# A change to a kernel

A Trainium2 kernel in raw Bass. Each change is traced through the code before it is run; then its result is given, and at the end why.

## The inputs

The reference program's inputs, by name, type and shape:

~~~text
dense_ctx: float32 [512, 16]
ids: int32 [512, 39]
tbl_0: float32 [12500, 32]
tbl_1: float32 [125000, 32]
tbl_2: float32 [1000, 32]
tbl_3: float32 [12500, 32]
tbl_4: float32 [12500, 32]
tbl_5: float32 [125000, 32]
tbl_6: float32 [1000, 32]
tbl_7: float32 [1250, 32]
tbl_8: float32 [125000, 32]
tbl_9: float32 [1000, 32]
tbl_10: float32 [1250, 32]
tbl_11: float32 [125000, 32]
tbl_12: float32 [12500, 32]
tbl_13: float32 [125000, 32]
tbl_14: float32 [12500, 32]
tbl_15: float32 [1000, 32]
tbl_16: float32 [1250, 32]
tbl_17: float32 [125000, 32]
tbl_18: float32 [1000, 32]
tbl_19: float32 [12500, 32]
tbl_20: float32 [1250, 32]
tbl_21: float32 [12500, 32]
tbl_22: float32 [1250, 32]
tbl_23: float32 [1000, 32]
tbl_24: float32 [1000, 32]
tbl_25: float32 [1000, 32]
tbl_26: float32 [12500, 32]
tbl_27: float32 [1000, 32]
tbl_28: float32 [12500, 32]
tbl_29: float32 [12500, 32]
tbl_30: float32 [1000, 32]
tbl_31: float32 [1000, 32]
tbl_32: float32 [12500, 32]
tbl_33: float32 [1250, 32]
tbl_34: float32 [1250, 32]
tbl_35: float32 [12500, 32]
tbl_36: float32 [12500, 32]
tbl_37: float32 [1000, 32]
tbl_38: float32 [12500, 32]
W_top1: float32 [757, 512]
b_top1: float32 [512]
W_top2: float32 [512, 256]
b_top2: float32 [256]
W_top3: float32 [256, 1]
L0_rec_w: float32 [32, 741, 32]
~~~

## The kernel

This version passes the check below.

~~~python
from contextlib import ExitStack
import numpy as np
import concourse.bass as bass
from concourse import mybir
ALU = mybir.AluOpType
ACT = mybir.ActivationFunctionType
BF16 = mybir.dt.bfloat16
F16 = mybir.dt.float16
F32 = mybir.dt.float32
F32R = mybir.dt.float32r
I32 = mybir.dt.int32
P = 128
F = 39
K = 32
B = 512
NCHUNK = B // P
G = P // K
NBLK = -(-F // G)
NDENSE = 16
H1, H2 = 512, 256
M1, M2 = H1 // P, H2 // P
TABLE_ROWS = [12500, 125000, 1000, 12500, 12500, 125000, 1000, 1250, 125000, 1000, 1250, 125000, 12500,
              125000, 12500, 1000, 1250, 125000, 1000, 12500, 1250, 12500, 1250, 1000, 1000, 1000, 12500,
              1000, 12500, 12500, 1000, 1000, 12500, 1250, 1250, 12500, 12500, 1000, 12500]
NHOT = 2
HOT_ROWS = 1000
NSLICE = 8
HP = HOT_ROWS // NSLICE
HOT_BUFS = 3
HOT_FIELDS = [f for f in range(F) if TABLE_ROWS[f] == HOT_ROWS][:G * NHOT]
ORDER = HOT_FIELDS + [f for f in range(F) if f not in HOT_FIELDS]
GROUP = 3
XSLOTS = 4
WCHUNK = 14
WSLOTS = 2
ZTILES = P // G
ZM = ZTILES // G
def in_block(J):
    return min(G, F - G * J)
def make_schedule():
    groups = []
    for J in range(NBLK):
        n = in_block(J)
        src = [G * J + r for r in range(n)]
        every = list(range(G))
        whole = J - J % GROUP
        for s in src:
            for I0 in range(0, whole, GROUP):
                groups.append((J, I0, GROUP, [[(s, every)]] * GROUP))
        for I in range(whole, J):
            groups.append((J, I, 1, [[(s, every)] for s in src[:GROUP]]))
        if n > GROUP and J > whole:
            groups.append((J, whole, J - whole, [[(src[GROUP], every)]] * (J - whole)))
        s = src
        if n == 4:
            groups.append((J, J, 1, [[(s[2], [0]), (s[0], [1]), (s[1], [2, 3])], [(s[3], [0, 2])]]))
        else:
            groups.append((J, J, 1, [[(s[2], [0]), (s[0], [1]), (s[1], [2])]]))
    return groups
GROUPS = make_schedule()
NGROUP = len(GROUPS)
TILE_BASE = [0]
PASS_BASE = [0]
for _g in GROUPS:
    TILE_BASE.append(TILE_BASE[-1] + len(_g[3]))
    PASS_BASE.append(PASS_BASE[-1] + sum(len(t) for t in _g[3]))
NTILE, NPASS = TILE_BASE[-1], PASS_BASE[-1]
NZ = -(-NTILE // ZTILES)
NWCHUNK = -(-NPASS // WCHUNK)
WCOLS = WCHUNK * P
NWCOL = -(-NWCHUNK // G)
GROUP_OF_TILE = [g for g in range(NGROUP) for _ in GROUPS[g][3]]
LAST_GROUP = [max(g for g in range(NGROUP) if GROUPS[g][0] == J) for J in range(NBLK)]
FIRST_GROUP = [min(g for g in range(NGROUP) if GROUPS[g][0] == J) for J in range(NBLK)]
EARLY_Z = 3
TURN_SPACE = 2
SEL_LAG = 2
def plan():
    steps, done, early, at, long = [], 0, None, 0, 0
    def sums(upto, exact):
        nonlocal done, early
        end = TILE_BASE[upto + 1] if upto >= 0 else 0
        while done < end and (exact or end - done >= G - done % G):
            n = min(G - done % G, end - done)
            steps.append(("sums", done, n))
            done += n
            if done % ZTILES == 0 or done == NTILE:
                zb = (done - 1) // ZTILES
                steps.append(("z", zb, sum(s[0] == "sums" for s in steps)))
                if zb == EARLY_Z - 1:
                    early = 0
    def turn(J):
        return [("keep", J), ("halve", J)] + [("lift", J, 0), ("lift", J, 1)]
    half = NSLICE // 2
    steps += [("split", 0, 0), ("split", 0, 1), ("ids", 0), ("split", 1, 0), ("look", 0, 0, half), ("w", 0),
              ("look", 0, half, NSLICE), ("split", 1, 1), ("ids", 1), ("keep", 0), ("look", 1, 0, half),
              ("halve", 0), ("look", 1, half, NSLICE), ("lift", 0, 0), ("lift", 0, 1), ("keep", 1), ("w", 1),
              ("halve", 1), ("tiles", 0), ("halve", 2), ("lift", 1, 0), ("keep", 2), ("lift", 1, 1), ("w", 2)]
    for J in range(1, NBLK):
        n = LAST_GROUP[J] + 1 - FIRST_GROUP[J]
        coming = turn(J + 1) if J + 1 < NBLK else []
        if J == 1:
            coming = coming[2:]
        space = max(1, min(TURN_SPACE, n // max(1, len(coming))))
        for g in range(FIRST_GROUP[J], LAST_GROUP[J] + 1):
            left = LAST_GROUP[J] - g + 1
            while coming and left <= space * len(coming):
                steps.append(coming.pop(0))
            if early is not None and early < M1 - 1 and (at > 0 or left > space * len(coming) + EARLY_Z):
                steps.append(("early", early, at))
                at += 1
                if at > EARLY_Z:
                    early, at = early + 1, 0
            elif J == NBLK - 1 and long < NZ and (long == 0 or ("z", long - 1) in [s[:2] for s in steps]):
                steps.append(("long", long))
                long += 1
            steps.append(("tiles", g))
            sums(g - SEL_LAG, False)
            sums(g - XSLOTS + 1, True)
        if J == 2:
            steps.append(("w", 3))
    sums(NGROUP - 2, True)
    steps += [("early", m, k) for m in range(early, M1 - 1) for k in range(EARLY_Z + 1)]
    steps += [("long", k) for k in range(long, NZ)]
    steps += [("late", m, zb) for m in range(M1 - 1) for zb in range(EARLY_Z, NZ - 1)]
    sums(NGROUP - 1, True)
    return steps
PLAN = plan()
LAST_FIRST = [M1 - 1] + list(range(M1 - 1))
assert NGROUP % 2 == 0
SPLITS = [s[1:] for s in PLAN if s[0] == "split"]
def pair_of(a, b):
    i, j = min(a, b), max(a, b)
    return i * (2 * F - i - 1) // 2 + (j - i - 1)
def lay_out_weights(w, W_top1):
    wst = np.zeros((NWCOL, G, K, WCHUNK, G, K), w.dtype)
    w1 = np.zeros((NZ * P, H1), W_top1.dtype)
    n = 0
    for g, (J, I0, nI, tiles) in enumerate(GROUPS):
        for i, tile in enumerate(tiles):
            I = I0 + i if nI > 1 else I0
            t = TILE_BASE[g] + i
            for src, rows in tile:
                c, at = n // WCHUNK, n % WCHUNK
                for r in rows:
                    a, b = ORDER[src], ORDER[G * I + r]
                    block = w[:, pair_of(a, b), :]
                    wst[c // G, c % G, :, at, r, :] = block if a > b else block.T
                    z = (t // ZTILES) * P + (t % G) * K + (t % ZTILES // G) * G + r
                    w1[z] = W_top1[pair_of(a, b)]
                n += 1
    return wst.reshape(NWCOL, P, WCOLS), w1
def dlrm_tower(nc, tables, ids, hot_ids, dense_t, wst, w1, w1d, w2, columns, y):
    with ExitStack() as ctx:
        def sb(name, shape, dt=F32):
            return ctx.enter_context(nc.sbuf_tensor(name, shape, dt))
        def sem(name):
            return ctx.enter_context(nc.semaphore(name))
        ids_sb = sb("ids_sb", [P, NCHUNK * F], I32)
        ident = sb("ident", [P, P])
        sel = sb("sel", [P, ZM, K])
        gathered = sb("gathered", [P, 2, NCHUNK, P])
        eT = sb("eT", [P, NBLK, B])
        halves = sb("halves", [P, 2, NCHUNK, G, 2, K])
        stack = sb("stack", [P, 2, G, B])
        w_lo = sb("w_lo", [P, NWCOL, WCOLS])
        w_hi = sb("w_hi", [P, NWCOL, WCOLS])
        wring = sb("wring", [P, WSLOTS, WCHUNK, P])
        prod = sb("prod", [P, XSLOTS, GROUP, B])
        hot = sb("hot", [P, HOT_BUFS, G, B], BF16)
        slice_rows = sb("slice_rows", [P, NSLICE])
        slice_rows_int = sb("slice_rows_int", [P, NSLICE], I32)
        columns_sb = sb("columns_sb", [P, M1 + 2 * M2])
        b1_sb = columns_sb[:, 0:M1]
        b2_sb = columns_sb[:, M1:M1 + M2]
        w3_sb = columns_sb[:, M1 + M2:]
        y_sb = sb("y_sb", [1, B])
        room = sb("room", [P, (NZ + M1 - 1) * B])
        z_sb = room[:, 0:NZ * B].rearrange("p (k b) -> p k b", k=NZ)
        h_early = room[:, NZ * B:].rearrange("p (k b) -> p k b", k=M1 - 1)
        ntab = NSLICE * K
        part_cols = G * NHOT * ntab // 2
        parts = [room[:, part_cols * i:part_cols * i + part_cols].bitcast(BF16)
                 .rearrange("p (f c) -> p f c", f=G * NHOT) for i in range(3)]
        mlp = sb("mlp", [P, NZ * H1 + M1 * H2 + H1 + B])
        w1_sb = mlp[:, 0:NZ * H1].rearrange("p (k n) -> p k n", k=NZ)
        at = NZ * H1
        w2_sb = mlp[:, at:at + M1 * H2].rearrange("p (k n) -> p k n", k=M1)
        at += M1 * H2
        w1d_sb = mlp[0:NDENSE, at:at + H1]
        dense_sb = mlp[0:NDENSE, at + H1:at + H1 + B]
        tab = mlp[:, 0:G * NHOT * ntab].rearrange("p (f c) -> p f c", f=G * NHOT)
        ids_half = [mlp[:, NZ * H1 + G * B // 2 * i:NZ * H1 + G * B // 2 * (i + 1)].bitcast(F16)
                    .rearrange("p (f b) -> p f b", f=G) for i in range(2)]
        ids_wide = [eT[:, NBLK - G * (i + 1):NBLK - G * i, :].bitcast(I32) for i in range(2)]
        h1_sum = [prod[:, 0, m, :] if m < GROUP else prod[:, 1, 0, :] for m in range(M1)]
        h1_sb = [prod[:, 2, m, :] if m < GROUP else prod[:, 1, 1, :] for m in range(M1)]
        h2_sb = [prod[:, 3, m, :] for m in range(M2)]
        t_ps = [ctx.enter_context(nc.psum_tensor(f"t_ps{i}", [P, GROUP, B], F32)) for i in range(2)]
        z_ps = ctx.enter_context(nc.psum_tensor("z_ps", [P, B], F32))
        side_ps = ctx.enter_context(nc.psum_tensor("side_ps", [P, B], F32))
        h1_ps = [t_ps[0][:, 0, :], t_ps[0][:, 1, :], t_ps[0][:, 2, :], side_ps[:, :]]
        h2_ps = [t_ps[1][:, 1, :], t_ps[1][:, 2, :]]
        y_ps = z_ps[0:1, :]
        look_ps = [t_ps[1][:, J, :] for J in range(NHOT)]
        def lift_ps(J, i):
            return z_ps if J < NHOT and i == 1 else side_ps
        ids_in = sem("ids_in")
        ids_wide_in = [sem(f"ids_wide_in{J}") for J in range(NHOT)]
        tab_in = [sem(f"tab_in{J}") for J in range(NHOT)]
        w_in = [sem(f"w_in{c}") for c in range(NWCOL)]
        mlp_in = sem("mlp_in")
        consts_zero = sem("consts_zero")
        consts_made = sem("consts_made")
        pad_zeroed = sem("pad_zeroed")
        rows_numbered = sem("rows_numbered")
        rows_made = sem("rows_made")
        ids_half_made = sem("ids_half_made")
        part_made = sem("part_made")
        rest_made = sem("rest_made")
        hot_made = sem("hot_made")
        hot_used = sem("hot_used")
        rows_in = [sem(f"rows_in{J}") for J in range(NBLK)]
        turned = sem("turned")
        turned_back = sem("turned_back")
        eT_made = sem("eT_made")
        hi_made = sem("hi_made")
        lo_made = sem("lo_made")
        lifted = sem("lifted")
        stack_made = sem("stack_made")
        w_hi_made = sem("w_hi_made")
        w_lo_made = sem("w_lo_made")
        wring_in = [sem(f"wring_in{i}") for i in range(WSLOTS)]
        tiles_made = sem("tiles_made")
        multiplied = sem("multiplied")
        summed = sem("summed")
        z_kept = sem("z_kept")
        early_made = sem("early_made")
        early_kept = sem("early_kept")
        h1_made = sem("h1_made")
        h1_added = sem("h1_added")
        h1_kept = sem("h1_kept")
        h2_made = sem("h2_made")
        h2_kept = sem("h2_kept")
        y_made = sem("y_made")
        y_kept = sem("y_kept")
        y_out = sem("y_out")
        mlp_loads = [(w1_sb, w1.rearrange("(k p) n -> p k n", p=P)),
                     (w2_sb, w2.rearrange("(k p) n -> p k n", p=P)),
                     (w1d_sb, w1d), (dense_sb, dense_t), (columns_sb[:, :], columns)]
        sums = [s for s in PLAN if s[0] == "sums"]
        sums_through = [next(i + 1 for i, s in enumerate(sums) if s[1] + s[2] >= TILE_BASE[g + 1])
                        for g in range(NGROUP)]
        chunk_last_group = [next(g for g in range(NGROUP)
                                 if PASS_BASE[g + 1] >= min(NPASS, (c + 1) * WCHUNK))
                            for c in range(NWCHUNK)]
        block = ctx.enter_context(nc.Block())
        @block.sync
        def _(sp):
            def load_hot(J):
                for f in range(G * J, G * J + G):
                    sp.dma_start(tab[0:HP, f, :], tables[ORDER[f]].rearrange("(p c) d -> p (c d)", c=NSLICE))\
                        .then_inc(tab_in[J], 16)
                sp.dma_start(ids_wide[J % 2], hot_ids[J:J + 1, :, :].broadcast_to([P, G, B]))\
                    .then_inc(ids_wide_in[J], 16)
            def load_w(c):
                sp.dma_start(w_lo[:, c, :], wst[c, :, :]).then_inc(w_in[c], 16)
            def fill_ring(c):
                sp.wait_ge(w_hi_made, c // G + 1)
                sp.wait_ge(w_lo_made, c // G + 1)
                if c >= WSLOTS:
                    sp.wait_ge(tiles_made, chunk_last_group[c - WSLOTS] + 1)
                q = K * (c % G)
                for i, part in enumerate((w_hi, w_hi, w_lo, w_lo)):
                    sp.dma_start(wring[K * i:K * i + K, c % WSLOTS, :, :].rearrange("p a b -> p (a b)"),
                                 part[q:q + K, c // G, :]).then_inc(wring_in[c % WSLOTS], 16)
            sp.dma_start(ids_sb[:, :], ids).then_inc(ids_in, 16)
            load_hot(0)
            for J in range(1, NHOT):
                load_hot(J)
            for c in range(NWCOL):
                load_w(c)
            fill_ring(0)
            fill_ring(1)
            sp.wait_ge(rest_made, 2 * NHOT)
            sp.wait_ge(part_made, 2 * NHOT)
            sp.wait_ge(hot_made, NHOT * NSLICE)
            for dst, src in mlp_loads:
                sp.dma_start(dst, src).then_inc(mlp_in, 16)
            for c in range(WSLOTS, NWCHUNK):
                fill_ring(c)
            sp.wait_ge(y_kept, 1)
            sp.dma_start(y.rearrange("b o -> o b"), y_sb[:, :]).then_inc(y_out, 16)
            sp.wait_ge(y_out, 16)
        @block.gpsimd
        def _(pool):
            pool.memset(ident[:, :], 0.0).then_inc(consts_zero, 1)
            pool.memset(sel[:, :, :], 1.0).then_inc(consts_zero, 1)
            pool.iota(slice_rows_int[:, :], pattern=[[1, NSLICE]], base=0,
                      channel_multiplier=NSLICE).then_inc(rows_numbered, 1)
            pool.wait_ge(consts_zero, 2)
            pool.affine_select(out=ident[:, :], in_=ident[:, :], compare_op=ALU.not_equal, fill=1.0, base=0,
                               pattern=[[-1, P]], channel_multiplier=1).then_inc(consts_made, 1)
            pool.affine_select(out=sel[:, :, :], in_=sel[:, :, :], compare_op=ALU.is_ge, fill=0.0, base=0,
                               pattern=[[P, ZM], [-K, K]], channel_multiplier=1).then_inc(consts_made, 1)
            pool.wait_ge(consts_made, 2)
            pool.affine_select(out=sel[:, :, :], in_=sel[:, :, :], compare_op=ALU.is_ge, fill=0.0, base=K - 1,
                               pattern=[[-P, ZM], [K, K]], channel_multiplier=-1).then_inc(consts_made, 1)
            pool.wait_ge(ids_in, 16)
            for J in range(NHOT, NBLK):
                if J >= NHOT + 2:
                    pool.wait_ge(turned, J - 2 - NHOT + 1)
                    pool.wait_ge(lo_made, J - 2 + 1)
                for r in range(in_block(J)):
                    f = ORDER[G * J + r]
                    for b in range(NCHUNK):
                        pool.indirect_dma_start(
                            gathered[:, J % 2, b, K * r:K * r + K], None, tables[f],
                            bass.IndirectOffsetOnAxis(ap=ids_sb[:, F * b + f:F * b + f + 1], axis=0),
                        ).then_inc(rows_in[J], 16)
        @block.scalar
        def _(act):
            act.wait_ge(rows_numbered, 1)
            act.activation(slice_rows[:, :], slice_rows_int[:, :], ACT.Copy).then_inc(rows_made, 1)
            looked_up = 0
            for step in PLAN:
                if step[0] == "w":
                    c = step[1]
                    act.wait_ge(w_in[c], 16)
                    act.activation(w_hi[:, c, :].bitcast(F32R), w_lo[:, c, :], ACT.Copy).then_inc(w_hi_made, 1)
                elif step[0] == "ids":
                    J = step[1]
                    act.wait_ge(ids_wide_in[J], 16)
                    if J >= 2:
                        act.wait_ge(hot_made, NSLICE * (J - 1))
                    act.activation(ids_half[J % 2], ids_wide[J % 2], ACT.Copy).then_inc(ids_half_made, 1)
                elif step[0] == "split":
                    J, i = step[1:]
                    of = slice(G * J, G * J + G)
                    if i == 0:
                        act.wait_ge(tab_in[J], 16 * G)
                    else:
                        act.wait_ge(rest_made, SPLITS.index((J, 0)) + 1)
                    act.activation(parts[i][0:HP, of, :], tab[0:HP, of, :], ACT.Copy).then_inc(part_made, 1)
                elif step[0] == "keep":
                    J = step[1]
                    n = K * in_block(J)
                    if J < NHOT:
                        act.wait_ge(hot_used, NSLICE * (J + 1))
                        if J == 0:
                            act.wait_ge(ids_half_made, 2)
                        act.activation(eT[:, J, :], look_ps[J], ACT.Copy).then_inc(eT_made, 1)
                    else:
                        act.wait_ge(turned, J - NHOT + 1)
                        act.activation(eT[0:n, J, :], side_ps[0:n, :], ACT.Copy).then_inc(eT_made, 1)
                elif step[0] == "halve":
                    J = step[1]
                    n = in_block(J)
                    if J >= 2:
                        act.wait_ge(lifted, 2 * (J - 1))
                    if J < NHOT:
                        act.wait_ge(turned_back, J + 1)
                        src = side_ps[:, :].rearrange("p (s r k) -> p s r k", s=NCHUNK, r=G)
                    else:
                        act.wait_ge(rows_in[J], 16 * n * NCHUNK)
                        src = gathered[:, J % 2, :, 0:K * n].rearrange("p s (r k) -> p s r k", k=K)
                    act.activation(halves[:, J % 2, :, 0:n, 0, :].bitcast(F32R), src,
                                   ACT.Copy).then_inc(hi_made, 1)
                elif step[0] == "lift":
                    J, i = step[1:]
                    act.wait_ge(lifted, 2 * J + i + 1)
                    if J >= 2 and i == 0:
                        act.wait_ge(tiles_made, LAST_GROUP[J - 2] + 1)
                    for r in range(2 * i, min(2 * i + 2, in_block(J))):
                        at = P // 2 * (r % 2)
                        for to in (0, P // 2):
                            ins = act.activation(stack[to:to + P // 2, J % 2, r, :].bitcast(F32R),
                                                 lift_ps(J, i)[at:at + P // 2, :], ACT.Copy)
                    ins.then_inc(stack_made, 1)
                elif step[0] == "z":
                    act.wait_ge(summed, step[2])
                    act.activation(z_sb[:, step[1], :], z_ps[:, :], ACT.Copy).then_inc(z_kept, 1)
                elif step[0] == "early" and step[2] == EARLY_Z:
                    m = step[1]
                    if m == 0:
                        act.wait_ge(mlp_in, 16 * len(mlp_loads))
                    act.wait_ge(early_made, m + 1)
                    act.activation(h_early[:, m, :], side_ps[:, :], ACT.Identity,
                                   bias=b1_sb[:, m:m + 1]).then_inc(early_kept, 1)
            act.wait_ge(h1_made, 1)
            act.wait_ge(summed, len(sums))
            act.activation(h1_sb[M1 - 1], h1_ps[M1 - 1], ACT.Relu, bias=b1_sb[:, M1 - 1:M1]).then_inc(h1_kept, 1)
            for m in range(M1 - 1):
                act.wait_ge(h1_added, m + 1)
                act.activation(h1_sb[m], h1_sum[m], ACT.Relu).then_inc(h1_kept, 1)
            for m in range(M2):
                act.wait_ge(h2_made, m + 1)
                act.activation(h2_sb[m], h2_ps[m], ACT.Relu, bias=b2_sb[:, m:m + 1]).then_inc(h2_kept, 1)
            act.wait_ge(y_made, 1)
            act.activation(y_sb[:, :], y_ps, ACT.Copy).then_inc(y_kept, 1)
        @block.vector
        def _(dve):
            for step in PLAN:
                if step[0] == "w":
                    c = step[1]
                    dve.wait_ge(w_hi_made, c + 1)
                    dve.tensor_tensor(w_lo[:, c, :].bitcast(F32R), w_lo[:, c, :], w_hi[:, c, :],
                                      ALU.subtract).then_inc(w_lo_made, 1)
                elif step[0] == "split":
                    J, i = step[1:]
                    of = slice(G * J, G * J + G)
                    dve.wait_ge(part_made, SPLITS.index((J, i)) + 1)
                    if i == 1:
                        dve.wait_ge(rest_made, SPLITS.index((J, 0)) + 1)
                    rest = tab[0:HP, of, :]
                    dve.tensor_tensor(parts[2][0:HP, of, :] if i else rest, rest, parts[i][0:HP, of, :],
                                      ALU.subtract).then_inc(rest_made, 1)
                elif step[0] == "look":
                    J, c0, c1 = step[1:]
                    if c0 == 0:
                        dve.wait_ge(rows_made, 1)
                        dve.wait_ge(ids_half_made, J + 1)
                    for c in range(c0, c1):
                        n = NSLICE * J + c
                        if n >= HOT_BUFS:
                            dve.wait_ge(hot_used, n - HOT_BUFS + 1)
                        dve.tensor_scalar(hot[0:HP, n % HOT_BUFS, :, :], ids_half[J % 2][0:HP, :, :],
                                          slice_rows[0:HP, c:c + 1], None, ALU.is_equal).then_inc(hot_made, 1)
                elif step[0] == "keep" and step[1] == NBLK - 1:
                    dve.memset(eT[K * in_block(NBLK - 1):P, NBLK - 1, :], 0.0).then_inc(pad_zeroed, 1)
                    dve.wait_ge(pad_zeroed, 1)
                elif step[0] == "halve":
                    J = step[1]
                    n = in_block(J)
                    dve.wait_ge(hi_made, J + 1)
                    if J < NHOT:
                        src = side_ps[:, :].rearrange("p (s r k) -> p s r k", s=NCHUNK, r=G)
                    else:
                        src = gathered[:, J % 2, :, 0:K * n].rearrange("p s (r k) -> p s r k", k=K)
                    dve.tensor_tensor(halves[:, J % 2, :, 0:n, 1, :].bitcast(F32R), src,
                                      halves[:, J % 2, :, 0:n, 0, :], ALU.subtract).then_inc(lo_made, 1)
                elif step[0] == "tiles":
                    g = step[1]
                    J, I0, nI, tiles = GROUPS[g]
                    n = len(tiles)
                    dve.wait_ge(tiles_made, g + 1)
                    if g == FIRST_GROUP[J]:
                        dve.wait_ge(eT_made, J + 1)
                    if g >= XSLOTS:
                        dve.wait_ge(summed, sums_through[g - XSLOTS])
                    if nI > 1:
                        field = eT[:, I0:I0 + n, :]
                    else:
                        field = eT[:, I0:I0 + 1, :].broadcast_to([P, n, B])
                    dve.tensor_tensor(prod[:, g % XSLOTS, 0:n, :], t_ps[g % 2][:, 0:n, :], field,
                                      ALU.mult).then_inc(multiplied, 1)
            for m in range(M1 - 1):
                dve.wait_ge(h1_made, m + 2)
                dve.wait_ge(early_kept, m + 1)
                if m == 0:
                    dve.wait_ge(summed, len(sums))
                dve.tensor_tensor(h1_sum[m], h1_ps[m], h_early[:, m, :], ALU.add).then_inc(h1_added, 1)
        @block.tensor
        def _(pe):
            passes = 0
            side_used = []
            def side_free():
                if side_used:
                    pe.wait_ge(*side_used[-1])
            for step in PLAN:
                if step[0] == "look":
                    J, c0, c1 = step[1:]
                    if c0 == 0:
                        pe.wait_ge(rest_made, SPLITS.index((J, 1)) + 1)
                    for c in range(c0, c1):
                        n = NSLICE * J + c
                        pe.wait_ge(hot_made, n + 1)
                        for i in range(3):
                            for r in range(G):
                                mm = pe.matmul(look_ps[J][K * r:K * r + K, :],
                                               parts[i][0:HP, G * J + r, K * c:K * c + K],
                                               hot[0:HP, n % HOT_BUFS, r, :],
                                               start=(c == 0 and i == 0), stop=(c == NSLICE - 1 and i == 2))
                        mm.then_inc(hot_used, 1)
                elif step[0] == "keep" and step[1] >= NHOT:
                    J = step[1]
                    n = K * in_block(J)
                    pe.wait_ge(rows_in[J], 16 * in_block(J) * NCHUNK)
                    side_free()
                    for b in range(NCHUNK):
                        mm = pe.transpose(side_ps[0:n, P * b:P * b + P], gathered[:, J % 2, b, 0:n], ident[:, :])
                    mm.then_inc(turned, 1)
                    side_used.append((eT_made, J + 1))
                elif step[0] == "halve" and step[1] < NHOT:
                    J = step[1]
                    pe.wait_ge(consts_made, 3)
                    pe.wait_ge(eT_made, J + 1)
                    side_free()
                    for b in range(NCHUNK):
                        mm = pe.transpose(side_ps[:, P * b:P * b + P], eT[:, J, P * b:P * b + P], ident[:, :])
                    mm.then_inc(turned_back, 1)
                    side_used.append((lo_made, J + 1))
                elif step[0] == "lift":
                    J, i = step[1:]
                    n = min(2, in_block(J) - 2 * i)
                    if i == 0:
                        pe.wait_ge(lo_made, J + 1)
                    if lift_ps(J, i) is side_ps:
                        side_free()
                        side_used.append((stack_made, 2 * J + i + 1))
                    elif J > 0:
                        pe.wait_ge(stack_made, 2 * J)
                    for b in range(NCHUNK):
                        mm = pe.transpose(lift_ps(J, i)[0:2 * K * n, P * b:P * b + P],
                                          halves[:, J % 2, b, 2 * i:2 * i + n, :, :]
                                          .rearrange("p r i k -> p (r i k)"), ident[:, :])
                    mm.then_inc(lifted, 1)
                elif step[0] == "tiles":
                    g = step[1]
                    J, I0, nI, tiles = GROUPS[g]
                    if g == FIRST_GROUP[J]:
                        pe.wait_ge(stack_made, 2 * J + 2)
                    if g == 1:
                        pe.wait_ge(eT_made, NHOT)
                    if g >= 2:
                        pe.wait_ge(multiplied, g - 1)
                    for i, tile in enumerate(tiles):
                        for k, (src, _) in enumerate(tile):
                            c = passes // WCHUNK
                            if passes % WCHUNK == 0:
                                pe.wait_ge(wring_in[c % WSLOTS], 16 * G * (c // WSLOTS + 1))
                            mm = pe.matmul(t_ps[g % 2][:, i, :],
                                           wring[:, c % WSLOTS, passes % WCHUNK, :].bitcast(F32R),
                                           stack[:, J % 2, src - G * J, :].bitcast(F32R),
                                           start=(k == 0), stop=(k == len(tile) - 1))
                            passes += 1
                    mm.then_inc(tiles_made, 1)
                elif step[0] == "sums":
                    for t in range(step[1], step[1] + step[2]):
                        g = GROUP_OF_TILE[t]
                        u = t % ZTILES
                        if t == step[1] or g != GROUP_OF_TILE[t - 1]:
                            pe.wait_ge(multiplied, g + 1)
                        if t == 0:
                            pe.wait_ge(stack_made, 2 * NHOT)
                        elif u == 0:
                            pe.wait_ge(z_kept, t // ZTILES)
                        mm = pe.matmul(z_ps[K * (u % G):K * (u % G) + K, :], sel[:, u // G, :],
                                       prod[:, g % XSLOTS, t - TILE_BASE[g], :],
                                       start=(u < G), stop=(u >= ZTILES - G or t >= NTILE - G))
                    mm.then_inc(summed, 1)
                elif step[0] == "early":
                    m, k = step[1:]
                    cols = slice(P * m, P * m + P)
                    if k == 0:
                        if m == 0:
                            pe.wait_ge(mlp_in, 16 * len(mlp_loads))
                        side_free()
                        pe.matmul(side_ps[:, :], w1d_sb[:, cols], dense_sb[:, :], start=True, stop=False)
                    else:
                        if m == 0:
                            pe.wait_ge(z_kept, k)
                        mm = pe.matmul(side_ps[:, :], w1_sb[:, k - 1, cols], z_sb[:, k - 1, :],
                                       start=False, stop=(k == EARLY_Z))
                        if k == EARLY_Z:
                            mm.then_inc(early_made, 1)
                            side_used.append((early_kept, m + 1))
                elif step[0] == "long":
                    k = step[1]
                    cols = slice(H1 - P, H1)
                    if k == 0:
                        side_free()
                        pe.matmul(side_ps[:, :], w1d_sb[:, cols], dense_sb[:, :], start=True, stop=False)
                    else:
                        pe.wait_ge(z_kept, k)
                        pe.matmul(side_ps[:, :], w1_sb[:, k - 1, cols], z_sb[:, k - 1, :], start=False, stop=False)
                elif step[0] == "late":
                    m, zb = step[1:]
                    if m == 0:
                        pe.wait_ge(z_kept, zb + 1)
                        pe.wait_ge(multiplied, NGROUP - 1)
                    pe.matmul(h1_ps[m], w1_sb[:, zb, P * m:P * m + P], z_sb[:, zb, :],
                              start=(zb == EARLY_Z), stop=False)
            for i, m in enumerate(LAST_FIRST):
                if i == 0:
                    pe.wait_ge(z_kept, NZ)
                pe.matmul(h1_ps[m], w1_sb[:, NZ - 1, P * m:P * m + P], z_sb[:, NZ - 1, :],
                          start=False, stop=True).then_inc(h1_made, 1)
            for i, k in enumerate(LAST_FIRST):
                pe.wait_ge(h1_kept, i + 1)
                if i == 0:
                    pe.wait_ge(multiplied, NGROUP)
                for m in range(M2):
                    mm = pe.matmul(h2_ps[m], w2_sb[:, k, P * m:P * m + P], h1_sb[k],
                                   start=(i == 0), stop=(i == M1 - 1))
                    if i == M1 - 1:
                        mm.then_inc(h2_made, 1)
            for k in range(M2):
                pe.wait_ge(h2_kept, k + 1)
                mm = pe.matmul(y_ps, w3_sb[:, k:k + 1], h2_sb[k], start=(k == 0), stop=(k == M2 - 1))
            mm.then_inc(y_made, 1)
def kernel(**inputs):
    import concourse.bacc as bacc
    from concourse.bass_utils import run_bass_kernel_spmd
    a = {k: np.asarray(v) for k, v in inputs.items()}
    wst, w1 = lay_out_weights(a["L0_rec_w"], a["W_top1"])
    arrays = {f"tbl_{f}": np.ascontiguousarray(a[f"tbl_{f}"]) for f in range(F)}
    arrays["ids"] = np.ascontiguousarray(a["ids"].reshape(NCHUNK, P, F).transpose(1, 0, 2).reshape(P, -1))
    arrays["hot_ids"] = np.ascontiguousarray(a["ids"].T[HOT_FIELDS].reshape(NHOT, G, B))
    arrays["dense_t"] = np.ascontiguousarray(a["dense_ctx"].T)
    arrays["wst"], arrays["w1"] = wst, w1
    arrays["w1d"] = np.ascontiguousarray(a["W_top1"][F * (F - 1) // 2:])
    arrays["w2"] = np.ascontiguousarray(a["W_top2"])
    arrays["columns"] = np.concatenate(
        [a[n].reshape(-1, P).T for n in ("b_top1", "b_top2", "W_top3")], axis=1)
    nc = bacc.Bacc("TRN2", target_bir_lowering=False, num_devices=1)
    ap = {name: nc.dram_tensor(name, v.shape, mybir.dt.from_np(v.dtype), kind="ExternalInput").ap()
          for name, v in arrays.items()}
    y = nc.dram_tensor("y", (B, 1), F32, kind="ExternalOutput").ap()
    dlrm_tower(nc, [ap[f"tbl_{f}"] for f in range(F)],
               *(ap[n] for n in ("ids", "hot_ids", "dense_t", "wst", "w1", "w1d", "w2", "columns")), y)
    r = run_bass_kernel_spmd(nc, [arrays], core_ids=[0])
    return r.results[0]["y"]
~~~

## The check

Each version is built for the chip and then run in the instruction-level simulator with its race detector on. The run must end, and the outputs must be finite and agree with the reference within bounds. A version can fail by a data race, a semaphore race, a deadlock, NaN or inf, wrong values, a read of memory that it has not written, or a refusal by the build. The simulator fills memory that was never written with NaN and refuses most reads of bytes that still belong to an earlier tile. The race detector takes semaphore waits and drains, with what follows from them, as order. Queue order serves between TensorE's matmuls and transposes, except in the row-tile case below; on another engine it does not order a compute instruction's write after an earlier compute instruction's read, whatever the distance. It also counts as data races, when nothing orders them, two engines on one PSUM bank and 32-partition quadrant, reads included; two matmuls from different row tiles of one tiling mode into one bank and quadrant; and two Pool instructions in which different Q7 cores both read or both write the same 16 partitions, the cores being counted from each operand's start partition. A wait on an engine's compute instruction covers its earlier compute instructions. Most reads of SBUF or PSUM bytes last written under another tensor's name are refused, padding included.

## Change 1, to the kernel above

~~~diff
--- before.py
+++ after.py
@@ -27,6 +27,9 @@
 NSLICE = 8
 HP = HOT_ROWS // NSLICE
 HOT_BUFS = 3
+GATHER_BUFS = 3
+STACKS = 3
+HELPED = 3
 HOT_FIELDS = [f for f in range(F) if TABLE_ROWS[f] == HOT_ROWS][:G * NHOT]
 ORDER = HOT_FIELDS + [f for f in range(F) if f not in HOT_FIELDS]
 GROUP = 3
@@ -92,10 +95,10 @@
     def turn(J):
         return [("keep", J), ("halve", J)] + [("lift", J, 0), ("lift", J, 1)]
     half = NSLICE // 2
-    steps += [("split", 0, 0), ("split", 0, 1), ("ids", 0), ("split", 1, 0), ("look", 0, 0, half), ("w", 0),
-              ("look", 0, half, NSLICE), ("split", 1, 1), ("ids", 1), ("keep", 0), ("look", 1, 0, half),
-              ("halve", 0), ("look", 1, half, NSLICE), ("lift", 0, 0), ("lift", 0, 1), ("keep", 1), ("w", 1),
-              ("halve", 1), ("tiles", 0), ("halve", 2), ("lift", 1, 0), ("keep", 2), ("lift", 1, 1), ("w", 2)]
+    steps += [("split", 0, 0), ("split", 0, 1), ("ids", 0), ("split", 1, 0), ("look", 0, 0, NSLICE),
+              ("split", 1, 1), ("ids", 1), ("keep", 0), ("look", 1, 0, half), ("w", 0), ("halve", 0),
+              ("look", 1, half, NSLICE), ("lift", 0, 0), ("lift", 0, 1), ("keep", 2), ("keep", 1), ("halve", 1),
+              ("tiles", 0), ("lift", 1, 0), ("lift", 1, 1), ("halve", 2)]
     for J in range(1, NBLK):
         n = LAST_GROUP[J] + 1 - FIRST_GROUP[J]
         coming = turn(J + 1) if J + 1 < NBLK else []
@@ -117,8 +120,7 @@
             steps.append(("tiles", g))
             sums(g - SEL_LAG, False)
             sums(g - XSLOTS + 1, True)
-        if J == 2:
-            steps.append(("w", 3))
+        steps += {2: [("w", 1)], 3: [("w", 2), ("w", 3)]}.get(J, [])
     sums(NGROUP - 2, True)
     steps += [("early", m, k) for m in range(early, M1 - 1) for k in range(EARLY_Z + 1)]
     steps += [("long", k) for k in range(long, NZ)]
@@ -128,6 +130,9 @@
 PLAN = plan()
 LAST_FIRST = [M1 - 1] + list(range(M1 - 1))
 assert NGROUP % 2 == 0
+HALVES = [s[1] for s in PLAN if s[0] == "halve"]
+KEEPS = [s[1] for s in PLAN if s[0] == "keep"]
+LIFTS = [s[1:] for s in PLAN if s[0] == "lift"]
 SPLITS = [s[1:] for s in PLAN if s[0] == "split"]
 def pair_of(a, b):
     i, j = min(a, b), max(a, b)
@@ -159,15 +164,14 @@
         ids_sb = sb("ids_sb", [P, NCHUNK * F], I32)
         ident = sb("ident", [P, P])
         sel = sb("sel", [P, ZM, K])
-        gathered = sb("gathered", [P, 2, NCHUNK, P])
+        gathered = sb("gathered", [P, GATHER_BUFS, NCHUNK, P])
         eT = sb("eT", [P, NBLK, B])
         halves = sb("halves", [P, 2, NCHUNK, G, 2, K])
-        stack = sb("stack", [P, 2, G, B])
+        stack = sb("stack", [P, STACKS, G, B])
         w_lo = sb("w_lo", [P, NWCOL, WCOLS])
         w_hi = sb("w_hi", [P, NWCOL, WCOLS])
         wring = sb("wring", [P, WSLOTS, WCHUNK, P])
         prod = sb("prod", [P, XSLOTS, GROUP, B])
-        hot = sb("hot", [P, HOT_BUFS, G, B], BF16)
         slice_rows = sb("slice_rows", [P, NSLICE])
         slice_rows_int = sb("slice_rows_int", [P, NSLICE], I32)
         columns_sb = sb("columns_sb", [P, M1 + 2 * M2])
@@ -192,6 +196,9 @@
         tab = mlp[:, 0:G * NHOT * ntab].rearrange("p (f c) -> p f c", f=G * NHOT)
         ids_half = [mlp[:, NZ * H1 + G * B // 2 * i:NZ * H1 + G * B // 2 * (i + 1)].bitcast(F16)
                     .rearrange("p (f b) -> p f b", f=G) for i in range(2)]
+        hot = [sb("hot", [P, G, B], BF16)] + [
+            of[:, n:n + G * B // 2].bitcast(BF16).rearrange("p (f b) -> p f b", f=G)
+            for of, n in ((room, 3 * part_cols), (mlp, G * NHOT * ntab))]
         ids_wide = [eT[:, NBLK - G * (i + 1):NBLK - G * i, :].bitcast(I32) for i in range(2)]
         h1_sum = [prod[:, 0, m, :] if m < GROUP else prod[:, 1, 0, :] for m in range(M1)]
         h1_sb = [prod[:, 2, m, :] if m < GROUP else prod[:, 1, 1, :] for m in range(M1)]
@@ -228,6 +235,7 @@
         lo_made = sem("lo_made")
         lifted = sem("lifted")
         stack_made = sem("stack_made")
+        stack_helped = sem("stack_helped")
         w_hi_made = sem("w_hi_made")
         w_lo_made = sem("w_lo_made")
         wring_in = [sem(f"wring_in{i}") for i in range(WSLOTS)]
@@ -284,7 +292,7 @@
             fill_ring(1)
             sp.wait_ge(rest_made, 2 * NHOT)
             sp.wait_ge(part_made, 2 * NHOT)
-            sp.wait_ge(hot_made, NHOT * NSLICE)
+            sp.wait_ge(hot_used, NHOT * NSLICE)
             for dst, src in mlp_loads:
                 sp.dma_start(dst, src).then_inc(mlp_in, 16)
             for c in range(WSLOTS, NWCHUNK):
@@ -308,14 +316,14 @@
                                pattern=[[-P, ZM], [K, K]], channel_multiplier=-1).then_inc(consts_made, 1)
             pool.wait_ge(ids_in, 16)
             for J in range(NHOT, NBLK):
-                if J >= NHOT + 2:
-                    pool.wait_ge(turned, J - 2 - NHOT + 1)
-                    pool.wait_ge(lo_made, J - 2 + 1)
+                if J >= NHOT + GATHER_BUFS:
+                    pool.wait_ge(turned, J - GATHER_BUFS - NHOT + 1)
+                    pool.wait_ge(lo_made, HALVES.index(J - GATHER_BUFS) + 1)
                 for r in range(in_block(J)):
                     f = ORDER[G * J + r]
                     for b in range(NCHUNK):
                         pool.indirect_dma_start(
-                            gathered[:, J % 2, b, K * r:K * r + K], None, tables[f],
+                            gathered[:, J % GATHER_BUFS, b, K * r:K * r + K], None, tables[f],
                             bass.IndirectOffsetOnAxis(ap=ids_sb[:, F * b + f:F * b + f + 1], axis=0),
                         ).then_inc(rows_in[J], 16)
         @block.scalar
@@ -357,24 +365,24 @@
                     J = step[1]
                     n = in_block(J)
                     if J >= 2:
-                        act.wait_ge(lifted, 2 * (J - 1))
+                        act.wait_ge(lifted, LIFTS.index((J - 2, 1)) + 1)
                     if J < NHOT:
                         act.wait_ge(turned_back, J + 1)
                         src = side_ps[:, :].rearrange("p (s r k) -> p s r k", s=NCHUNK, r=G)
                     else:
                         act.wait_ge(rows_in[J], 16 * n * NCHUNK)
-                        src = gathered[:, J % 2, :, 0:K * n].rearrange("p s (r k) -> p s r k", k=K)
+                        src = gathered[:, J % GATHER_BUFS, :, 0:K * n].rearrange("p s (r k) -> p s r k", k=K)
                     act.activation(halves[:, J % 2, :, 0:n, 0, :].bitcast(F32R), src,
                                    ACT.Copy).then_inc(hi_made, 1)
                 elif step[0] == "lift":
                     J, i = step[1:]
-                    act.wait_ge(lifted, 2 * J + i + 1)
-                    if J >= 2 and i == 0:
-                        act.wait_ge(tiles_made, LAST_GROUP[J - 2] + 1)
+                    act.wait_ge(lifted, LIFTS.index((J, i)) + 1)
+                    if J >= STACKS and i == 0:
+                        act.wait_ge(tiles_made, LAST_GROUP[J - STACKS] + 1)
                     for r in range(2 * i, min(2 * i + 2, in_block(J))):
                         at = P // 2 * (r % 2)
-                        for to in (0, P // 2):
-                            ins = act.activation(stack[to:to + P // 2, J % 2, r, :].bitcast(F32R),
+                        for to in (0, P // 2) if J >= HELPED else (0,):
+                            ins = act.activation(stack[to:to + P // 2, J % STACKS, r, :].bitcast(F32R),
                                                  lift_ps(J, i)[at:at + P // 2, :], ACT.Copy)
                     ins.then_inc(stack_made, 1)
                 elif step[0] == "z":
@@ -424,7 +432,7 @@
                         n = NSLICE * J + c
                         if n >= HOT_BUFS:
                             dve.wait_ge(hot_used, n - HOT_BUFS + 1)
-                        dve.tensor_scalar(hot[0:HP, n % HOT_BUFS, :, :], ids_half[J % 2][0:HP, :, :],
+                        dve.tensor_scalar(hot[n % HOT_BUFS][0:HP, :, :], ids_half[J % 2][0:HP, :, :],
                                           slice_rows[0:HP, c:c + 1], None, ALU.is_equal).then_inc(hot_made, 1)
                 elif step[0] == "keep" and step[1] == NBLK - 1:
                     dve.memset(eT[K * in_block(NBLK - 1):P, NBLK - 1, :], 0.0).then_inc(pad_zeroed, 1)
@@ -432,20 +440,28 @@
                 elif step[0] == "halve":
                     J = step[1]
                     n = in_block(J)
-                    dve.wait_ge(hi_made, J + 1)
+                    dve.wait_ge(hi_made, HALVES.index(J) + 1)
                     if J < NHOT:
                         src = side_ps[:, :].rearrange("p (s r k) -> p s r k", s=NCHUNK, r=G)
                     else:
-                        src = gathered[:, J % 2, :, 0:K * n].rearrange("p s (r k) -> p s r k", k=K)
+                        src = gathered[:, J % GATHER_BUFS, :, 0:K * n].rearrange("p s (r k) -> p s r k", k=K)
                     dve.tensor_tensor(halves[:, J % 2, :, 0:n, 1, :].bitcast(F32R), src,
                                       halves[:, J % 2, :, 0:n, 0, :], ALU.subtract).then_inc(lo_made, 1)
+                elif step[0] == "lift" and step[1] < HELPED:
+                    J, i = step[1:]
+                    dve.wait_ge(lifted, LIFTS.index((J, i)) + 1)
+                    for r in range(2 * i, 2 * i + 2):
+                        at = P // 2 * (r % 2)
+                        ins = dve.tensor_copy(stack[P // 2:P, J % STACKS, r, :].bitcast(F32R),
+                                              lift_ps(J, i)[at:at + P // 2, :])
+                    ins.then_inc(stack_helped, 1)
                 elif step[0] == "tiles":
                     g = step[1]
                     J, I0, nI, tiles = GROUPS[g]
                     n = len(tiles)
                     dve.wait_ge(tiles_made, g + 1)
                     if g == FIRST_GROUP[J]:
-                        dve.wait_ge(eT_made, J + 1)
+                        dve.wait_ge(eT_made, KEEPS.index(J) + 1)
                     if g >= XSLOTS:
                         dve.wait_ge(summed, sums_through[g - XSLOTS])
                     if nI > 1:
@@ -465,8 +481,12 @@
             passes = 0
             side_used = []
             def side_free():
-                if side_used:
-                    pe.wait_ge(*side_used[-1])
+                while side_used:
+                    pe.wait_ge(*side_used.pop())
+            def stack_there(J, i):
+                pe.wait_ge(stack_made, LIFTS.index((J, i)) + 1)
+                if J < HELPED:
+                    pe.wait_ge(stack_helped, LIFTS.index((J, i)) + 1)
             for step in PLAN:
                 if step[0] == "look":
                     J, c0, c1 = step[1:]
@@ -479,7 +499,7 @@
                             for r in range(G):
                                 mm = pe.matmul(look_ps[J][K * r:K * r + K, :],
                                                parts[i][0:HP, G * J + r, K * c:K * c + K],
-                                               hot[0:HP, n % HOT_BUFS, r, :],
+                                               hot[n % HOT_BUFS][0:HP, r, :],
                                                start=(c == 0 and i == 0), stop=(c == NSLICE - 1 and i == 2))
                         mm.then_inc(hot_used, 1)
                 elif step[0] == "keep" and step[1] >= NHOT:
@@ -488,28 +508,30 @@
                     pe.wait_ge(rows_in[J], 16 * in_block(J) * NCHUNK)
                     side_free()
                     for b in range(NCHUNK):
-                        mm = pe.transpose(side_ps[0:n, P * b:P * b + P], gathered[:, J % 2, b, 0:n], ident[:, :])
+                        mm = pe.transpose(side_ps[0:n, P * b:P * b + P], gathered[:, J % GATHER_BUFS, b, 0:n], ident[:, :])
                     mm.then_inc(turned, 1)
-                    side_used.append((eT_made, J + 1))
+                    side_used.append((eT_made, KEEPS.index(J) + 1))
                 elif step[0] == "halve" and step[1] < NHOT:
                     J = step[1]
                     pe.wait_ge(consts_made, 3)
-                    pe.wait_ge(eT_made, J + 1)
+                    pe.wait_ge(eT_made, KEEPS.index(J) + 1)
                     side_free()
                     for b in range(NCHUNK):
                         mm = pe.transpose(side_ps[:, P * b:P * b + P], eT[:, J, P * b:P * b + P], ident[:, :])
                     mm.then_inc(turned_back, 1)
-                    side_used.append((lo_made, J + 1))
+                    side_used.append((lo_made, HALVES.index(J) + 1))
                 elif step[0] == "lift":
                     J, i = step[1:]
                     n = min(2, in_block(J) - 2 * i)
                     if i == 0:
-                        pe.wait_ge(lo_made, J + 1)
+                        pe.wait_ge(lo_made, HALVES.index(J) + 1)
                     if lift_ps(J, i) is side_ps:
                         side_free()
-                        side_used.append((stack_made, 2 * J + i + 1))
+                        side_used.append((stack_made, LIFTS.index((J, i)) + 1))
+                        if J < HELPED:
+                            side_used.append((stack_helped, LIFTS.index((J, i)) + 1))
                     elif J > 0:
-                        pe.wait_ge(stack_made, 2 * J)
+                        stack_there(J - 1, 1)
                     for b in range(NCHUNK):
                         mm = pe.transpose(lift_ps(J, i)[0:2 * K * n, P * b:P * b + P],
                                           halves[:, J % 2, b, 2 * i:2 * i + n, :, :]
@@ -519,9 +541,9 @@
                     g = step[1]
                     J, I0, nI, tiles = GROUPS[g]
                     if g == FIRST_GROUP[J]:
-                        pe.wait_ge(stack_made, 2 * J + 2)
+                        stack_there(J, 1)
                     if g == 1:
-                        pe.wait_ge(eT_made, NHOT)
+                        pe.wait_ge(eT_made, KEEPS.index(NHOT - 1) + 1)
                     if g >= 2:
                         pe.wait_ge(multiplied, g - 1)
                     for i, tile in enumerate(tiles):
@@ -531,7 +553,7 @@
                                 pe.wait_ge(wring_in[c % WSLOTS], 16 * G * (c // WSLOTS + 1))
                             mm = pe.matmul(t_ps[g % 2][:, i, :],
                                            wring[:, c % WSLOTS, passes % WCHUNK, :].bitcast(F32R),
-                                           stack[:, J % 2, src - G * J, :].bitcast(F32R),
+                                           stack[:, J % STACKS, src - G * J, :].bitcast(F32R),
                                            start=(k == 0), stop=(k == len(tile) - 1))
                             passes += 1
                     mm.then_inc(tiles_made, 1)
@@ -542,7 +564,7 @@
                         if t == step[1] or g != GROUP_OF_TILE[t - 1]:
                             pe.wait_ge(multiplied, g + 1)
                         if t == 0:
-                            pe.wait_ge(stack_made, 2 * NHOT)
+                            stack_there(NHOT - 1, 1)
                         elif u == 0:
                             pe.wait_ge(z_kept, t // ZTILES)
                         mm = pe.matmul(z_ps[K * (u % G):K * (u % G) + K, :], sel[:, u // G, :],
~~~

### Trace

1. The hunks, in order.
- Constants `GATHER_BUFS = 3`, `STACKS = 3`, `HELPED = 3`.
- `plan()`: opening steps reordered; ("keep", 2) comes before ("keep", 1). "w" 1 moves behind block 2, and "w" 2 and 3 behind block 3.
- Index lists `HALVES`, `KEEPS`, `LIFTS`.
- `gathered` 2 to 3 slots, `stack` 2 to 3 slots. `hot` becomes a list: one own tensor, one view of `room`, one view of `mlp`.
- New semaphore `stack_helped`. SP waits on `hot_used` where it waited on `hot_made`.
- Pool and ACT: new slot numbers and semaphore targets. For J < 3 the ACT lift writes only `stack[0:64]`.
- DVE: new "lift" branch copying `lift_ps` into `stack[64:128]`.
- PE: `side_free` drains its list; `stack_there` waits on both stack semaphores.

2. Sizes. Tiles are 4J+2 per block for J = 0..8 and 28 for J = 9: 162 + 28 = 190, so NZ = 6. Passes are 180 + 30 = 210, so NWCHUNK = 15 and NWCOL = 4. Groups per block are 1, 3, 4, 5, 7, 8, 9, 11, 12, 10: 70 in all, even as asserted. `gathered` grows 2048 bytes, `stack` grows 8192, `hot` shrinks 8192. The total is 202,960 bytes per partition against about 208 KiB usable. It fits with about 10 KB left.

3. The `hot` views. `part_cols` = 8·256/2 = 1024, so the parts take `room[0:3072]` and hot[1] takes `room[3072:4096]` of 4608. `tab` is `mlp[0:2048]`, hot[2] is `mlp[2048:3072]`, and `ids_half` starts at 3072. No overlap among live views.
Does a later write hit hot[2] early? `w1_sb` covers mlp 0:3072, but `sp.wait_ge(hot_used, NHOT * NSLICE)` waits for all 16 looks. hot[1] lies under `h_early`, written only after `early_made`, and PE reaches that after its looks and `mlp_in`. Each hot slot is reused only after `hot_used` n-2. Closed.

4. The new keep order. KEEPS begins 0, 2, 1, so `KEEPS.index(2)+1` = 2 and `KEEPS.index(1)+1` = 3. ACT increments `eT_made` in that order. Block 2 of `eT` lies under `ids_wide[1]`; does keep 2 overwrite unread ids? Keep 0 comes earlier on ACT and waits `ids_half_made` 2, which covers the ids 1 activation. Closed.

5. The `gathered` ring. At J = 5 Pool waits `turned` ≥ 1 (PE read slot 2 for block 2) and `lo_made` ≥ `HALVES.index(2)+1` = 3. DVE's low half waited `hi_made`, so ACT's read is covered too. J = 9 waits `turned` 5 and `lo_made` 7, the finish of block 6 in slot 0. Closed.

6. The weights. Chunk 4 starts at pass 56, in block 4 (passes 40..59); "w" 1 is planned behind block 2. Chunk 8 starts at pass 112, the first of block 7, and chunk 12 at 168; "w" 2 and 3 come behind block 3. Each is planned ahead of its use, so no cycle through `fill_ring` arises.

7. Opening steps, for a cycle. PE: look 0, first half of look 1, halve 0 (`eT_made` ≥ 1), second half of look 1, lift (0,0), lift (0,1), keep 2, halve 1, tiles 0, lift (1,0), lift (1,1). DVE runs w 0 and halve 0 between the halves of look 1. That waits ACT's w 0 and halve 0, and halve 0 needs only `turned_back` 1 from PE, issued before look 1's second half. Keep 2 on PE pops `stack_helped` 1 and `stack_made` 1, both produced on `lifted` 1. Halve 1 waits `eT_made` 3, which needs `turned` 1 and `hot_used` 16, both earlier on PE. Lift (1,0) waits `lo_made` 2, which DVE makes before tiles 0. No cycle.

8. The new DVE copies, operands first. `dve.tensor_copy(stack[P // 2:P, J % STACKS, r, :].bitcast(F32R), lift_ps(J, i)[at:at + P // 2, :])` reads one PSUM tensor and writes SBUF; VectorE may do both. Starts are 0 or 64. J = 0, 1, 2 take stack slots 0, 1, 2 for the first time, so no earlier reader exists. The two engines write disjoint halves, and `stack_there` waits on both. The writes are in order.

9. The reads of those copies. For lift (0,0), `lift_ps` is `side_ps`. ACT runs `act.wait_ge(lifted, LIFTS.index((J, i)) + 1)`, that is `lifted` ≥ 1, then for r = 0 reads `side_ps[0:64]` and for r = 1 `side_ps[64:128]`. DVE runs `dve.wait_ge(lifted, LIFTS.index((J, i)) + 1)`, the same value, then reads the same `side_ps[0:64]` and `side_ps[64:128]`. One bank, the same quadrants, two engines.
Does any wait order the two? ACT's copies end in `stack_made` 1, which only PE waits on. DVE's end in `stack_helped` 1, which only PE waits on. Before its copies DVE has look 1's second half, whose `hot_used` waits say nothing of ACT's lift. ACT has only `lifted` 1 between halve 0 and these copies. Neither engine awaits the other's copy, in either direction.
The Trainium skill's PSUM page says that ScalarE reading against VectorE reading one bank and quadrant raises a collision and that readers mostly get wrong data. The check counts reads as well. This stays open: a bank conflict.

10. Could the r order keep them apart, one engine on the low half while the other is on the high half? Both loops start at r = 0 with `at` = 0, so the first copies aim at the same partitions. Nothing in the code staggers them.

11. The other helped lifts. Lift (0,1) and (1,1) do the same on `z_ps`, and (1,0), (2,0), (2,1) on `side_ps`. For J ≥ 3 ACT alone copies, for `to in (0, P // 2) if J >= HELPED else (0,)`, and the conflict disappears. The halve steps read `side_ps` from both engines too, but DVE waits `hi_made` first, so those are ordered.

12. `side_free`: after lift (0,0) the list holds both semaphores and both are popped. A wait popped once was made by PE and remains in force for later PE work. The z bank's first sum uses `stack_there(NHOT - 1, 1)`, which covers both readers. Closed.

13. Weighing. Space, operand rules, rings, reordering and waits for a cycle all close. The one fault is the pair of unordered ACT and DVE reads of a single PSUM bank in each helped lift, first in lift (0,0), met on every schedule since no semaphore chain links them. The forecast is a data race by PSUM bank conflict, first on `side_ps`.

Verdict before the run: it fails with a data race (chance of passing: 4 in 100).

### Result

The version failed with a data race.

~~~text
PsumBankConflict: PSUM bank conflict (core 0): Activation READ(side_ps) and the earlier DVE READ(side_ps) both use PSUM bank 7, partitions 0-31, and nothing orders them: the earlier instruction is DVE instruction #23 and engine Activation is only synchronized with DVE instructions through #22.
Prior Instruction I-826 : DVE TensorCopy wait:S[lifted]>=1 out=[dt.float32r@stack_set+393216:[[6144, 64], [1, 512]]] in=[dt.float32@side_ps_set:[[512, 64], [1, 512]]] 
Current Instruction I-600 : ACT Activation wait:S[lifted]>=1 out=[dt.float32r@stack_set:[[6144, 64], [1, 512]]] in=[dt.float32@side_ps_set:[[512, 64], [1, 512]], 0, 1, 0] func=ActivationFunctionType.Copy 
~~~

## Trying a fix

Step 9 found this fault: `Activation READ(side_ps)` I-600 and the DVE TensorCopy I-826, DVE instruction #23, both wait only for `lifted` 1 and use bank 7, partitions 0-31. A repair that keeps both engines' copies must order every helped pair; a wait on ACT's `stack_made` does so for `side_ps` and `z_ps` alike.

~~~diff
--- before.py
+++ after.py
@@ -450,5 +450,5 @@
                 elif step[0] == "lift" and step[1] < HELPED:
                     J, i = step[1:]
-                    dve.wait_ge(lifted, LIFTS.index((J, i)) + 1)
+                    dve.wait_ge(stack_made, LIFTS.index((J, i)) + 1)
                     for r in range(2 * i, 2 * i + 2):
                         at = P // 2 * (r % 2)
~~~

`stack_made` comes from the last ACT copy of that lift, so it covers all its reads and, through ACT's wait on `lifted`, the transposes. PE waits for both stack semaphores before it writes the bank again, so no later ACT read meets the DVE copies. ACT's helped lifts need no later DVE step, so no cycle appears, and no space is added. The remaining risk is a fault elsewhere that the first one hid. Chance of passing: 91 in 100.

The patched version passed the check.

The run confirms that the added order ends the reported conflict and shows no second fault; the patched version was not run on a chip. The patch cures the fault. It gives up the overlap of ACT's and DVE's copies within one helped lift, but keeps DVE's share of the copies, and the two can still work on `side_ps` and `z_ps` at once. ACT could instead wait on `stack_helped` before its helped copies; that form was not run.

## Why change 1 failed

The deciding rule is in the check and in the Trainium skill's PSUM page: two engines on one bank and quadrant conflict, reads included. In the passing kernel ACT alone made these copies, and PE's waits on `stack_made` kept the next writes off the bank. That page measured ScalarE and VectorE reads raising `PSUM_COLLISION` with mostly wrong data, so a chip would be harmed where the reads overlap; not run.

The trace in hindsight. Step 9 decided it, and it holds; step 10 rightly found nothing that staggers the copies. The recounted figures hold: 190 tiles, 210 passes, 70 groups, 202,960 bytes. The result settles the pair of step 9, which the trace placed first on `side_ps`. The further conflicts of step 11 on lifts (0,1), (1,0), (1,1), (2,0) and (2,1) were not reached in that run; in the patched version the same wait orders each of them.

To carry over. When a PSUM tile's evacuation is split between ScalarE and VectorE, check that a wait orders any two of their reads that fall in the same bank and quadrant; a wait that both share on the producer does not order them, and disjoint destinations in SBUF do not separate the reads.
